# A change to a kernel

A Trainium2 kernel in Tile for eight cores. Each change is traced through the code before it is run; then its result is given, and at the end why.

## The inputs

From the reference program:

~~~python
kernel_name = 'mk_prb_d1_jaxref_r8_7d6433'
~~~

The reference program's inputs, by name, type and shape, before any split over the cores:

~~~text
L0_attn_x: bfloat16 [8, 512, 128]
L0_attn_W_Q: bfloat16 [128, 128]
L0_attn_W_K: bfloat16 [128, 128]
L0_attn_W_V: bfloat16 [128, 128]
L0_attn_W_O: bfloat16 [128, 128]
L0_ffn_Wg: bfloat16 [8, 128]
L0_ffn_W1: bfloat16 [8, 352, 128]
L0_ffn_W2: bfloat16 [8, 128, 352]
L0_ffn_W3: bfloat16 [8, 352, 128]
~~~

## The kernel

This version passes the check below. Lines that stand in the diff are not repeated here, as marked.

~~~python
import math
import numpy as np
from concourse import bass, mybir
from concourse.kernels.custom_comms.mesh import tile_mesh_allgather_device
F32 = mybir.dt.float32
I32 = mybir.dt.int32
BF16 = mybir.dt.bfloat16
AF = mybir.ActivationFunctionType
ALU = mybir.AluOpType
AX = mybir.AxisListType
NT = 4
NH = 16
HD = 8
NG = 4
NE = 8
HID = 352
CAP = 192
CH = [(0, 128), (128, 128), (256, 96)]
ALL8 = ("core_a", "core_b", "hbm")
GROUPS = [list(range(8))]
STAND = 1.3
ISQ = 1.0 / math.sqrt(HD)
def input_shard_spec():
    return {
        "L0_attn_x": (ALL8, None, None),
        "L0_ffn_W1": (ALL8, None, None),
        "L0_ffn_W2": (ALL8, None, None),
        "L0_ffn_W3": (ALL8, None, None),
    }
def rope_table():
    inv = 1.0 / 10000.0 ** (np.arange(0, HD, 2, dtype=np.float32) / HD)
    t = (4 * np.arange(128)[:, None] + np.arange(4)[None, :]).astype(np.float32)
    f = t[:, :, None] * inv[None, None, :].astype(np.float32)
    cos = np.repeat(np.cos(f), 2, axis=-1)
    sin = np.repeat(np.sin(f), 2, axis=-1)
    sin[..., 0::2] *= -1.0
    return np.stack([cos, sin], axis=1).astype(np.float32).reshape(128, 64)
# ... lines 38 to 50 stand in the diff
            return mmp.tile(shape, dt, tag="mm", name=name)
        xt = cp.tile([128, NT, 128], BF16, name="xt")
        nc.sync.dma_start(out=xt[:], in_=x[0].rearrange("(p i) d -> p i d", i=NT))
        wn = cp.tile([128, 4, 128], BF16, name="wn")
        gn = cp.tile([8, 128], BF16, name="gn")
# ... lines 56 to 67 stand in the diff
            nc.sync.dma_start(
                out=en[:, k, 0:2, :], in_=ins[nm][0, 0:256, :].rearrange("(c p) d -> p c d", p=128)
# ... lines 70 to 93 stand in the diff
            out=tri[:], in_=tri[:], compare_op=ALU.is_ge, fill=0.0, base=0,
            pattern=[[1, 128]], channel_multiplier=-1,
        )
        G.affine_select(
# ... lines 98 to 111 stand in the diff
        xT = cp.tile([128, NT, 128], BF16, name="xT")
        S.copy(xT[:], px[:])
        st = cp.tile([128, NT, 6], F32, name="st")
        mv = cp.tile([128, NT, 2], F32, name="mv")
        for i in range(NT):
# ... lines 117 to 194 stand in the diff
            Sn = rtab[:, 1].unsqueeze(2).to_broadcast([128, NT, 8, HD])
            a = wk.tile([128, NT, 8, HD], F32, name="ra")
            b = wk.tile([128, NT, 8, HD], F32, name="rb")
            q = wk.tile([128, NT, 8, HD], F32, name="rq")
            E.tensor_tensor(b[:, :, :, 0::2], P[:, :, :, 1::2], Sn[:, :, :, 0::2], op=ALU.mult)
# ... lines 200 to 391 stand in the diff
                    sc[:, jj, :],
                    lhsT=QT[g][32 * j : 32 * j + 25, 1, kc * 128 : kc * 128 + 128],
# ... lines 394 to 463 stand in the diff
        )
        nc.sync.dma_start(
            out=out[:, :, :].rearrange("b (p i) d -> p b (i d)", i=NT), in_=full[:]
        )
~~~

## The check

Each version is built for the chip and then run in the instruction-level simulator with its race detector on. The run must end, and the outputs must be finite and agree with the reference within bounds. A version can fail by a data race, a semaphore race, a deadlock, NaN or inf, wrong values, a read of memory that it has not written, or a refusal by the build. The simulator fills memory that was never written with NaN and refuses most reads of bytes that still belong to an earlier tile. Tile gives a tile its slot at its first write; tiles of one tag take their slots in the order in which the code first writes them, while other ready work may be reordered; a deadlock over slots is found when the kernel is built.

## Change 1, to the kernel above

~~~diff
--- before.py
+++ after.py
@@ -38,13 +38,15 @@
 def kernel(tc, ins, outs):
     nc = tc.nc
     x, out = ins["L0_attn_x"], outs[0]
+    ET_ = mybir.EngineType
     with (
         tc.sbuf_pool(name="c", bufs=1) as cp,
         tc.sbuf_pool(name="w", bufs=2) as wk,
-        tc.sbuf_pool(name="pt", bufs=3) as ptp,
+        tc.sbuf_pool(name="pt", bufs=5) as ptp,
         tc.psum_pool(name="sc", bufs=2) as scp,
         tc.psum_pool(name="av", bufs=1) as avp,
         tc.psum_pool(name="mm", bufs=3) as mmp,
+        tc.manual_schedule(engines={ET_.PE, ET_.Activation, ET_.DVE, ET_.Pool}),
     ):
         V, G, S, T = nc.vector, nc.gpsimd, nc.scalar, nc.tensor
         def mm(shape, dt, name):
@@ -56,12 +58,11 @@
         tab = cp.tile([128, 2, NT, HD], F32, name="tab")
         nc.scalar.dma_start(out=wn[:, 0, :], in_=ins["L0_attn_W_Q"][:, :])
         nc.sync.dma_start(out=wn[:, 1, :], in_=ins["L0_attn_W_K"][:, :])
-        nc.scalar.dma_start(
+        nc.scalar.dma_start(out=wn[:, 2, :], in_=ins["L0_attn_W_V"][:, :])
+        nc.sync.dma_start(
             out=tab[:].rearrange("p a i d -> p (a i d)"), in_=nc.inline_tensor(rope_table(), name="rope")[:, :]
         )
-        nc.sync.dma_start(out=wn[:, 2, :], in_=ins["L0_attn_W_V"][:, :])
         nc.scalar.dma_start(out=gn[:], in_=ins["L0_ffn_Wg"][:, :])
-        nc.sync.dma_start(out=wn[:, 3, :], in_=ins["L0_attn_W_O"][:, :])
         en = cp.tile([128, 2, 3, 128], BF16, name="en")
         e2 = cp.tile([128, HID], BF16, name="e2")
         for k, nm in enumerate(["L0_ffn_W1", "L0_ffn_W3"]):
@@ -70,24 +71,28 @@
             )
             nc.sync.dma_start(out=en[0:96, k, 2, :], in_=ins[nm][0, 256:352, :])
         nc.sync.dma_start(out=e2[:], in_=ins["L0_ffn_W2"][0])
+        nc.sync.dma_start(out=wn[:, 3, :], in_=ins["L0_attn_W_O"][:, :])
         ident = cp.tile([128, 128], BF16, name="ident")
         G.memset(ident[:], 0.0)
         G.affine_select(
             out=ident[:], in_=ident[:], compare_op=ALU.not_equal, fill=1.0, base=0,
             pattern=[[-1, 128]], channel_multiplier=1,
         )
+        warm = cp.tile([128, 1], F32, name="warm")
+        V.memset(warm[:], 0.0)
+        S.activation(warm[:], warm[:], AF.Exp)
         negones = cp.tile([128, 128], BF16, name="negones")
         V.memset(negones[:], -1.0)
-        ones = cp.tile([128, 128], BF16, name="ones")
-        V.memset(ones[:], 1.0)
         qp = [cp.tile([128, NT, 4, 32], BF16, name=f"qp{g}") for g in range(NG)]
         kp = [cp.tile([128, NT, 4, 32], BF16, name=f"kp{g}") for g in range(NG)]
         QT = [cp.tile([128, 2, 512], BF16, name=f"QT{g}") for g in range(NG)]
-        for g in range(NG):
-            V.memset(qp[g][:, :, :, 24:32], 0.0)
-            V.memset(kp[g][:, :, :, 24:32], -1.0)
-        vaug = cp.tile([128, NT, NH, 9], BF16, name="vaug")
-        V.memset(vaug[:, :, :, 8:9], 1.0)
+        vaug = cp.tile([128, NT, NH, 32], BF16, name="vaug")
+        twice = float(np.frombuffer(np.array([0x3F803F80], np.uint32).tobytes(), np.float32)[0])
+        V.memset(kp[0][:, :, :, 24:32], -1.0)
+        V.memset(qp[0][:, :, :, 24:32], 0.0)
+        V.memset(vaug[:, :, :, 8:32].bitcast(F32), twice)
+        mhalf = cp.tile([128, NT], F32, name="mhalf")
+        G.memset(mhalf[:], -0.5)
         tri = cp.tile([128, 128], BF16, name="tri")
         G.memset(tri[:], 1.0)
         G.affine_select(
@@ -98,14 +103,12 @@
             out=tri[:], in_=tri[:], compare_op=ALU.not_equal, fill=-1024.0, base=0,
             pattern=[[-1, 128]], channel_multiplier=1,
         )
-        iota = cp.tile([128, CAP], F32, name="iota")
-        G.iota(iota[:], pattern=[[1, CAP]], base=0, channel_multiplier=0, allow_small_or_imprecise_dtypes=True)
-        iob = cp.tile([128, CAP], BF16, name="iob")
-        G.tensor_copy(iob[:], iota[:])
-        ET = HID * 2 + 3 * 128
-        mine = cp.tile([128, ET], BF16, name="mine")
-        every = cp.tile([128, NE, ET], BF16, name="every")
-        G.memset(mine[96:128, 2 * HID + 256 :], 0.0)
+        A = scp.tile([128, 2, 512], F32, tag="sc", name="A")
+        B = scp.tile([128, 2, 1024], BF16, tag="sc", name="B")
+        pj0 = A[:, 0, 0:256].rearrange("p (i c) -> p i c", i=NT)
+        wb0 = A[:, 0, 256:320]
+        pV = A[:, 1, :].rearrange("p (i c) -> p i c", i=NT)
+        Av = avp.tile([128, 512], F32, tag="av", name="Av")
         px = mm([128, 4, 128], BF16, "px")
         for i in range(NT):
             T.transpose(px[:, i, :], xt[:, i, :], ident[:])
@@ -117,78 +120,70 @@
             V.bn_stats(st[:, i, :], xt[:, i, :])
         for i in range(NT):
             V.bn_aggr(mv[:, i, :], st[:, i, :])
+        rs = cp.tile([128, NT], F32, name="rs")
+        rs2 = cp.tile([128, NT], F32, name="rs2")
+        rs2b = cp.tile([128, NT, 128], BF16, name="rs2b")
+        nmr = cp.tile([128, NT], F32, name="nmr")
+        G.tensor_scalar(rs2[:], mv[:, :, 1], 1e-5, None, op0=ALU.add)
+        G.tensor_tensor(rs[:], rs2[:], mhalf[:], op=ALU.pow)
+        G.tensor_tensor(rs2[:], rs[:], rs[:], op=ALU.mult)
+        G.tensor_copy(rs2b[:], rs2[:].unsqueeze(2).to_broadcast([128, NT, 128]))
+        G.tensor_tensor(nmr[:], mv[:, :, 0], rs[:], op=ALU.mult)
+        G.tensor_scalar(nmr[:], nmr[:], -1.0, None, op0=ALU.mult)
         WT = cp.tile([128, 392], BF16, name="WT")
-        woT = cp.tile([128, 128], BF16, name="woT")
         w4 = WT[:, 0:256].rearrange("p (g k c) -> p g k c", g=4, k=2)
         pw = mm([128, 2, 128], BF16, "pw")
-        T.transpose(pw[:, 0, :], wn[:, 0, :], ident[:])
-        S.copy(w4[:, :, 0, :], pw[:, 0, :].rearrange("p (g c) -> p g c", g=4))
-        T.transpose(pw[:, 1, :], wn[:, 1, :], ident[:])
-        S.copy(w4[:, :, 1, :], pw[:, 1, :].rearrange("p (g c) -> p g c", g=4))
-        hv = cp.tile([128, NT], F32, name="hv")
-        V.tensor_scalar(hv[:], mv[:, :, 1], 1e-5, None, op0=ALU.add)
-        rs = cp.tile([128, NT], F32, name="rs")
-        V.tensor_scalar(rs[:].bitcast(I32), hv[:].bitcast(I32), -0.5, 1597463007.0, op0=ALU.mult, op1=ALU.add)
-        nw = cp.tile([128, NT], F32, name="nw")
-        for _ in range(3):
-            V.tensor_tensor(nw[:], rs[:], rs[:], op=ALU.mult)
-            V.scalar_tensor_tensor(nw[:], nw[:], -0.5, hv[:], op0=ALU.mult, op1=ALU.mult)
-            V.scalar_tensor_tensor(rs[:], nw[:], 1.5, rs[:], op0=ALU.add, op1=ALU.mult)
+        for k in range(2):
+            T.transpose(pw[:, k, :], wn[:, k, :], ident[:])
+            S.copy(w4[:, :, k, :], pw[:, k, :].rearrange("p (g c) -> p g c", g=4))
+        wvc = cp.tile([128, 128], BF16, name="wvc")
+        wvs = cp.tile([128, 1], F32, name="wvs")
         rtab = cp.tile([128, 2, NT, HD], F32, name="rtab")
+        V.tensor_reduce(wvs[:], wn[:, 2, :], axis=AX.X, op=ALU.add)
+        V.tensor_scalar(wvs[:], wvs[:], 1.0 / 128, None, op0=ALU.mult)
+        V.tensor_scalar(wvc[:], wn[:, 2, :], wvs[:, 0:1], None, op0=ALU.subtract)
         V.tensor_tensor(
             rtab[:], tab[:], rs[:].unsqueeze(1).unsqueeze(3).to_broadcast([128, 2, NT, HD]), op=ALU.mult
         )
-        rs2 = cp.tile([128, NT], F32, name="rs2")
-        V.tensor_tensor(rs2[:], rs[:], rs[:], op=ALU.mult)
-        pjs = [scp.tile([128, 2, 512], F32, tag="sc", name=f"pj{k}") for k in range(2)]
-        pj = [pjs[i // 2][:, i % 2, :] for i in range(NT)]
-        wb = avp.tile([128, 512], F32, tag="av", name="wb")
-        wbs = cp.tile([128, 392], F32, name="wbs")
-        pp = cp.tile([128, NT, 392], F32, name="pp")
-        def project(lo, hi):
-            T.matmul(wb[:, lo:hi], lhsT=negones[:], rhs=WT[:, lo:hi], start=True, stop=True)
-            S.copy(wbs[:, lo:hi], wb[:, lo:hi])
-            for i in range(NT):
-                T.matmul(pj[i][:, lo:hi], lhsT=xT[:, i, :], rhs=WT[:, lo:hi], start=True, stop=True)
-        def centre(lo, hi):
-            for i in range(NT):
-                V.scalar_tensor_tensor(
-                    pp[:, i, lo:hi], wbs[:, lo:hi], mv[:, i, 0:1], pj[i][:, lo:hi], op0=ALU.mult, op1=ALU.add
-                )
-        project(0, 64)
-        centre(0, 64)
-        sq = cp.tile([128, NT, 256], F32, name="sq")
+        wbs = cp.tile([128, 264], F32, name="wbs")
+        pp = cp.tile([128, NT, 264], F32, name="pp")
+        T.matmul(wb0, lhsT=negones[:], rhs=WT[:, 0:64], start=True, stop=True)
+        S.copy(wbs[:, 0:64], wb0)
+        for i in range(NT):
+            T.matmul(pj0[:, i, :], lhsT=xT[:, i, :], rhs=WT[:, 0:64], start=True, stop=True)
+        for i in range(NT):
+            V.scalar_tensor_tensor(
+                pp[:, i, 0:64], wbs[:, 0:64], mv[:, i, 0:1], pj0[:, i, :], op0=ALU.mult, op1=ALU.add
+            )
         nq = cp.tile([128, NT, 32], F32, name="nq")
         nk = cp.tile([128, NG, NT, 4], BF16, name="nk")
         zz_ = cp.tile([128, NT, 16], F32, name="zz_")
         zi = cp.tile([128, NT, 16], I32, name="zi")
-        def square(g, n):
-            S.activation(sq[:, :, g * 64 : (g + n) * 64], pp[:, :, g * 64 : (g + n) * 64], AF.Square)
-        def standin(g, n):
-            V.tensor_reduce(
-                nq[:, :, g * 8 : (g + n) * 8],
-                sq[:, :, g * 64 : (g + n) * 64].rearrange("p i (h d) -> p i h d", d=HD),
-                axis=AX.X, op=ALU.add,
+        def norms(g):
+            sq = wk.tile([128, NT, 8, HD], F32, name="sq")
+            P = pp[:, :, g * 64 : g * 64 + 64].rearrange("p i (h d) -> p i h d", h=8)
+            if g == 0:
+                S.activation(sq[:], P, AF.Square)
+            else:
+                G.tensor_tensor(sq[:], P, P, op=ALU.mult)
+            G.tensor_tensor(sq[:, :, :, 0:4], sq[:, :, :, 0:4], sq[:, :, :, 4:8], op=ALU.add)
+            G.tensor_tensor(sq[:, :, :, 0:2], sq[:, :, :, 0:2], sq[:, :, :, 2:4], op=ALU.add)
+            G.tensor_tensor(nk[:, g], sq[:, :, 4:8, 0], sq[:, :, 4:8, 1], op=ALU.add)
+            o = nq[:, :, g * 8 : g * 8 + 4]
+            G.tensor_tensor(o, sq[:, :, 0:4, 0], sq[:, :, 0:4, 1], op=ALU.add)
+            G.tensor_tensor(o, o, rs2[:].unsqueeze(2).to_broadcast([128, NT, 4]), op=ALU.mult)
+        def ksum(g, ps):
+            for i in range(NT):
+                T.matmul(ps, lhsT=rs2b[:, i, :], rhs=nk[:, g, i, :], start=(i == 0), stop=(i == NT - 1))
+        def standin(g, ps):
+            zs = zz_[:, :, g * 4 : g * 4 + 4]
+            zo = zi[:, :, g * 4 : g * 4 + 4]
+            V.scalar_tensor_tensor(
+                zs, nq[:, :, g * 8 : g * 8 + 4], STAND * STAND / 512,
+                ps.unsqueeze(1).to_broadcast([128, NT, 4]), op0=ALU.mult, op1=ALU.mult,
             )
-            V.tensor_tensor(
-                nq[:, :, g * 8 : (g + n) * 8], nq[:, :, g * 8 : (g + n) * 8],
-                rs2[:].unsqueeze(2).to_broadcast([128, NT, 8 * n]), op=ALU.mult,
-            )
-            ps = mm([128, 16], F32, "ps")
-            for gg in range(g, g + n):
-                V.tensor_copy(nk[:, gg], nq[:, :, gg * 8 + 4 : gg * 8 + 8])
-                for i in range(NT):
-                    T.matmul(
-                        ps[:, gg * 4 : gg * 4 + 4], lhsT=ones[:], rhs=nk[:, gg, i, :], start=(i == 0), stop=(i == NT - 1)
-                    )
-                zs = zz_[:, :, gg * 4 : gg * 4 + 4]
-                V.scalar_tensor_tensor(
-                    zs, nq[:, :, gg * 8 : gg * 8 + 4], STAND * STAND / 512,
-                    ps[:, gg * 4 : gg * 4 + 4].unsqueeze(1).to_broadcast([128, NT, 4]), op0=ALU.mult, op1=ALU.mult,
-                )
-                zo = zi[:, :, gg * 4 : gg * 4 + 4]
-                V.tensor_scalar(zo, zs.bitcast(I32), 0.5, 531919360.0, op0=ALU.mult, op1=ALU.add)
-                V.tensor_copy(qp[gg][:, :, :, 24], zo.bitcast(F32))
+            V.tensor_scalar(zo, zs.bitcast(I32), 0.5, 531919360.0, op0=ALU.mult, op1=ALU.add)
+            V.tensor_copy(qp[g][:, :, :, 24], zo.bitcast(F32))
         def rope(g, E):
             P = pp[:, :, g * 64 : g * 64 + 64].rearrange("p i (h d) -> p i h d", h=8)
             C = rtab[:, 0].unsqueeze(2).to_broadcast([128, NT, 8, HD])
@@ -200,192 +195,215 @@
             E.tensor_tensor(b[:, :, :, 1::2], P[:, :, :, 0::2], Sn[:, :, :, 1::2], op=ALU.mult)
             E.tensor_tensor(a[:], P, C, op=ALU.mult)
             E.tensor_tensor(q[:], a[:], b[:], op=ALU.add)
+            D = S.copy if E is V else G.tensor_copy
+            E.tensor_copy(kp[g][:, :, :, 0:8], q[:, :, 4:8, :])
             E.tensor_copy(qp[g][:, :, :, 0:8], q[:, :, 0:4, :])
-            E.tensor_copy(kp[g][:, :, :, 0:8], q[:, :, 4:8, :])
-            D = S.copy if E is V else G.tensor_copy
+            D(kp[g][:, :, :, 8:16], q[:, :, 4:8, :])
             D(qp[g][:, :, :, 16:24], q[:, :, 0:4, :])
-            D(kp[g][:, :, :, 8:16], q[:, :, 4:8, :])
+            E.tensor_tensor(kp[g][:, :, :, 16:24], q[:, :, 4:8, :], kp[g][:, :, :, 0:8], op=ALU.subtract)
             E.tensor_tensor(qp[g][:, :, :, 8:16], q[:, :, 0:4, :], qp[g][:, :, :, 0:8], op=ALU.subtract)
-            E.tensor_tensor(kp[g][:, :, :, 16:24], q[:, :, 4:8, :], kp[g][:, :, :, 0:8], op=ALU.subtract)
-        def flip(g):
-            pq = mm([128, 2, 512], BF16, "pq")
-            for k, src in ((1, kp[g]), (0, qp[g])):
-                for i in range(NT):
-                    T.transpose(
-                        pq[:, k, i * 128 : i * 128 + 128], src[:, i].rearrange("p j c -> p (j c)"), ident[:]
-                    )
-            if g == 0:
-                S.copy(QT[g][:, 1], pq[:, 1])
-                V.tensor_copy(QT[g][:, 0], pq[:, 0])
-            else:
-                V.tensor_copy(QT[g][:], pq[:])
-        square(0, 1)
+        pqs = {}
+        def flip(g, k):
+            if k == 1:
+                pqs[g] = mm([128, 2, 512], BF16, "pq")
+            for i in range(NT):
+                T.transpose(
+                    pqs[g][:, k, i * 128 : i * 128 + 128],
+                    (qp[g], kp[g])[k][:, i].rearrange("p j c -> p (j c)"), ident[:],
+                )
+        pvT = B[:, 1, 512:640]
+        pgT = B[:, 1, 640:648]
+        norms(0)
+        T.transpose(pvT, wvc[:], ident[:])
+        T.transpose(pgT, gn[:], ident[0:8, 0:8])
+        S.copy(WT[:, 264:392], pvT)
+        S.copy(WT[:, 256:264], pgT)
+        for i in range(NT):
+            T.matmul(pV[:, i, :], lhsT=xT[:, i, :], rhs=WT[:, 264:392], start=True, stop=True)
+        wbr = Av[:, 0:200]
+        T.matmul(wbr, lhsT=negones[:], rhs=WT[:, 64:264], start=True, stop=True)
+        S.copy(wbs[:, 64:264], wbr)
+        rest = []
+        for i in range(NT):
+            if i % 2 == 0:
+                r = mm([128, 2, 200], F32, "rest")
+            rest.append(r[:, i % 2, :])
+            T.matmul(rest[i], lhsT=xT[:, i, :], rhs=WT[:, 64:264], start=True, stop=True)
+        ET = HID * 2 + 3 * 128
+        mine = cp.tile([128, ET], BF16, name="mine")
+        every = cp.tile([128, NE, ET], BF16, name="every")
+        pe = [B[:, 0, 0:384], B[:, 0, 384:768], B[:, 1, 0:384]]
+        for k in range(2):
+            for c, (o, n) in enumerate(CH):
+                T.transpose(pe[k][:, o : o + n], en[0:n, k, c, :], ident[0:n, 0:n])
         rope(0, V)
-        standin(0, 1)
-        flip(0)
-        pv = mm([128, 2, 128], BF16, "pv")
-        T.transpose(pv[:, 0, :], wn[:, 2, :], ident[:])
-        T.transpose(pv[:, 1, 0:8], gn[:], ident[0:8, 0:8])
-        S.copy(WT[:, 264:392], pv[:, 0, :])
-        S.copy(WT[:, 256:264], pv[:, 1, 0:8])
-        project(64, 392)
-        centre(64, 392)
-        square(1, 3)
-        G.tensor_tensor(
-            vaug[:, :, :, 0:8], pp[:, :, 264:392].rearrange("p i (h d) -> p i h d", h=NH),
-            rs[:].unsqueeze(2).unsqueeze(3).to_broadcast([128, NT, NH, 8]), op=ALU.mult,
-        )
+        for k in range(2):
+            S.copy(mine[:, k * HID : k * HID + HID], pe[k][:, 0:HID])
+        ps0 = Av[:, 256:260]
+        ksum(0, ps0)
+        standin(0, ps0)
+        flip(0, 1)
+        flip(0, 0)
+        for i in range(NT):
+            S.mul(vaug[:, i, :, 0:8], pV[:, i, :].rearrange("p (h d) -> p h d", h=NH), rs[:, i : i + 1])
+        S.copy(QT[0][:, 1], pqs[0][:, 1])
+        V.tensor_copy(QT[0][:, 0], pqs[0][:, 0])
+        for c, (o, n) in enumerate(CH):
+            T.transpose(pe[2][0:n, c * 128 : c * 128 + 128], e2[:, o : o + n], ident[:])
+        S.copy(mine[:, 2 * HID : 2 * HID + 256], pe[2][:, 0:256])
+        S.copy(mine[0:96, 2 * HID + 256 :], pe[2][0:96, 256:384])
+        G.memset(mine[96:128, 2 * HID + 256 :], 0.0)
+        tile_mesh_allgather_device(tc, every[:], mine[:], "R p f -> S p R f", replica_groups=GROUPS)
+        for g in range(1, NG):
+            G.memset(qp[g][:, :, :, 24:32], 0.0)
+            G.memset(kp[g][:, :, :, 24:32], -1.0)
+        iota = cp.tile([128, CAP], F32, name="iota")
+        G.iota(iota[:], pattern=[[1, CAP]], base=0, channel_multiplier=0, allow_small_or_imprecise_dtypes=True)
+        iob = cp.tile([128, CAP], BF16, name="iob")
+        G.tensor_copy(iob[:], iota[:])
+        ones = cp.tile([128, 128], BF16, name="ones")
+        G.memset(ones[:], 1.0)
+        xn = cp.tile([128, NT, 128], BF16, name="xn")
+        def centre(lo, hi):
+            for i in range(NT):
+                V.scalar_tensor_tensor(
+                    pp[:, i, lo:hi], wbs[:, lo:hi], mv[:, i, 0:1], rest[i][:, lo - 64 : hi - 64],
+                    op0=ALU.mult, op1=ALU.add,
+                )
         lg = cp.tile([128, NT, NE], F32, name="lg")
-        V.tensor_tensor(lg[:], pp[:, :, 256:264], rs[:].unsqueeze(2).to_broadcast([128, NT, NE]), op=ALU.mult)
-        xn = cp.tile([128, NT, 128], BF16, name="xn")
-        def routing1():
-            for i in range(NT):
-                V.tensor_scalar(
-                    xn[:, i, :], xt[:, i, :], mv[:, i, 0:1], rs[:, i : i + 1], op0=ALU.subtract, op1=ALU.mult
-                )
         m8 = cp.tile([128, NT, 8], F32, name="m8")
         sel = cp.tile([128, NT, NE], BF16, name="sel")
         posf = cp.tile([128, NT, NE], F32, name="posf")
         ex = cp.tile([128, NT, NE], F32, name="ex")
         cwb = cp.tile([128, NT, NE], BF16, name="cwb")
-        def routing2():
+        z1 = cp.tile([128, NT], F32, name="z1")
+        z2 = cp.tile([128, NT], F32, name="z2")
+        pos = {}
+        def route_a():
+            V.tensor_tensor(lg[:], pp[:, :, 256:264], rs[:].unsqueeze(2).to_broadcast([128, NT, NE]), op=ALU.mult)
             for i in range(NT):
                 V.max(m8[:, i, :], lg[:, i, :])
             V.tensor_tensor(sel[:], lg[:], m8[:, :, 1:2].to_broadcast([128, NT, NE]), op=ALU.is_ge)
-            pos = mm([128, NT, NE], F32, "pos")
-            T.matmul(pos[:], lhsT=tri[:], rhs=sel[:], start=True, stop=False, skip_group_check=True)
+            V.tensor_tensor(ex[:], lg[:], m8[:, :, 0:1].to_broadcast([128, NT, NE]), op=ALU.subtract)
+        def route_b():
+            p = pos[0] = mm([128, NT, NE], F32, "pos")
+            T.matmul(p[:], lhsT=tri[:], rhs=sel[:], start=True, stop=False, skip_group_check=True)
             for k in range(1, NT):
                 T.matmul(
-                    pos[:, k:NT, :], lhsT=ones[:], rhs=sel[:, 0 : NT - k, :], start=False, stop=(k == NT - 1),
+                    p[:, k:NT, :], lhsT=ones[:], rhs=sel[:, 0 : NT - k, :], start=False, stop=(k == NT - 1),
                     skip_group_check=True,
                 )
-            V.tensor_scalar(posf[:], pos[:], 1024.0, None, op0=ALU.add)
-            V.tensor_tensor(ex[:], lg[:], m8[:, :, 0:1].to_broadcast([128, NT, NE]), op=ALU.subtract)
             S.activation(ex[:], ex[:], AF.Exp)
-        def routing3():
-            z1 = cp.tile([128, NT], F32, name="z1")
-            z2 = cp.tile([128, NT], F32, name="z2")
+        def route_c():
+            V.tensor_scalar(posf[:], pos[0][:], 1024.0, None, op0=ALU.add)
+        def route_d():
             V.tensor_reduce(z1[:], ex[:], axis=AX.X, op=ALU.add)
             V.tensor_tensor(ex[:], sel[:], ex[:], op=ALU.mult)
             V.tensor_reduce(z2[:], ex[:], axis=AX.X, op=ALU.add)
             V.scalar_tensor_tensor(z2[:], z1[:], 1e-20, z2[:], op0=ALU.mult, op1=ALU.add)
             V.reciprocal(z2[:], z2[:])
             V.tensor_tensor(cwb[:], ex[:], z2[:].unsqueeze(2).to_broadcast([128, NT, NE]), op=ALU.mult)
-        def wo():
-            p = mm([128, 128], BF16, "pwo")
-            T.transpose(p[:], wn[:, 3, :], ident[:])
-            V.tensor_copy(woT[:], p[:])
-        def expert_w(k):
-            def f():
-                pe = mm([128, 3, 128], BF16, "pe")
-                for c, (o, n) in enumerate(CH):
-                    T.transpose(pe[:, c, 0:n], en[0:n, k, c, :], ident[0:n, 0:n])
-                V.tensor_copy(mine[:, k * HID : k * HID + HID], pe[:].rearrange("p c n -> p (c n)")[:, 0:HID])
-            return f
-        def expert_w2():
-            pe = mm([128, 3, 128], BF16, "pe2")
-            for c, (o, n) in enumerate(CH):
-                T.transpose(pe[0:n, c, :], e2[:, o : o + n], ident[:])
-            V.tensor_copy(mine[:, 2 * HID : 2 * HID + 256], pe[:, 0:2, :].rearrange("p c n -> p (c n)"))
-            V.tensor_copy(mine[0:96, 2 * HID + 256 :], pe[0:96, 2, :])
-        def gather():
-            tile_mesh_allgather_device(tc, every[:], mine[:], "R p f -> S p R f", replica_groups=GROUPS)
         oh = cp.tile([128, NT, NE, CAP], BF16, name="oh")
         xe = cp.tile([128, 4, 2, CAP], BF16, name="xe")
         ohT = cp.tile([128, 12, 512], BF16, name="ohT")
         cws = cp.tile([128, 4, 3], F32, name="cws")
         ys = cp.tile([128, 12, 128], BF16, name="ys")
-        acc = cp.tile([128, NT, 128], F32, name="acc")
-        hTs = {}
-        def onehot(e):
-            def f():
-                for i in range(NT):
-                    V.tensor_scalar(oh[:, i, e, :], iob[:], posf[:, i, e : e + 1], None, op0=ALU.is_equal)
-            return f
+        woT = cp.tile([128, 128], BF16, name="woT")
+        hTs, hs, us = {}, {}, {}
+        live = {}
+        def onehot(e, E=None):
+            for i in range(NT):
+                (E or V).tensor_scalar(oh[:, i, e, :], iob[:], posf[:, i, e : e + 1], None, op0=ALU.is_equal)
         def ohp(i, p):
             return oh[:, i, 2 * p : 2 * p + 2, :].rearrange("p e s -> p (e s)")
-        def dispatch(p):
-            def f():
-                px_ = mm([128, 2 * CAP], F32, "pxe")
-                for i in range(NT):
-                    T.matmul(px_[:], lhsT=xn[:, i, :], rhs=ohp(i, p), start=(i == 0), stop=(i == NT - 1))
-                V.tensor_copy(xe[:, p].rearrange("p e s -> p (e s)"), px_[:])
-            return f
-        def weights_of_slots():
-            pc_ = mm([128, 4, 3, 2], F32, "pcw")
-            for p in range(4):
+        def dispatch_a(p):
+            live["d", p] = t = mm([128, 2 * CAP], F32, "pxe")
+            for i in range(NT):
+                T.matmul(t[:], lhsT=xn[:, i, :], rhs=ohp(i, p), start=(i == 0), stop=(i == NT - 1))
+        def dispatch_b(p):
+            V.tensor_copy(xe[:, p].rearrange("p e s -> p (e s)"), live.pop(("d", p))[:])
+        def slotw_a(ps):
+            live["c"] = t = mm([128, 4, 3, 2], F32, "pcw")
+            for p in ps:
                 for c in range(3):
                     for i in range(NT):
                         T.matmul(
-                            pc_[:, p, c, :], lhsT=ohp(i, p)[:, c * 128 : c * 128 + 128],
+                            t[:, p, c, :], lhsT=ohp(i, p)[:, c * 128 : c * 128 + 128],
                             rhs=cwb[:, i, 2 * p : 2 * p + 2], start=(i == 0), stop=(i == NT - 1),
                         )
-            V.tensor_scalar(cws[:, :, 0], pc_[:, :, 0, 0], 0.5, None, op0=ALU.mult)
-            V.tensor_scalar(cws[:, :, 2], pc_[:, :, 2, 1], 0.5, None, op0=ALU.mult)
-            V.tensor_scalar(cws[0:64, :, 1], pc_[0:64, :, 1, 0], 0.5, None, op0=ALU.mult)
-            V.tensor_scalar(cws[64:128, :, 1], pc_[64:128, :, 1, 1], 0.5, None, op0=ALU.mult)
-        def turn(ch0):
-            def f():
-                po_ = mm([128, 2, 4, 128], BF16, "poh")
-                for k in range(2):
-                    ch = ch0 + k
-                    for i in range(NT):
-                        T.transpose(po_[:, k, i, :], ohp(i, ch // 3)[:, (ch % 3) * 128 : (ch % 3) * 128 + 128], ident[:])
-                V.tensor_copy(ohT[:, ch0 : ch0 + 2, :], po_[:].rearrange("p k i t -> p k (i t)"))
-            return f
-        def hidden(e, c):
-            def f():
-                o, n = CH[c]
-                if c == 0:
-                    hTs[e] = wk.tile([128, 3, CAP], BF16, name="hT")
-                h = mm([128, 2, CAP], F32, "h")
-                rhs = xe[:, e // 2, e % 2, :]
-                T.matmul(h[0:n, 0, :], lhsT=every[:, e, o : o + n], rhs=rhs, start=True, stop=True)
-                T.matmul(h[0:n, 1, :], lhsT=every[:, e, HID + o : HID + o + n], rhs=rhs, start=True, stop=True)
-                th = wk.tile([128, CAP], BF16, name="th")
-                u = wk.tile([128, CAP], F32, name="u")
-                S.activation(th[0:n, :], h[0:n, 0, :], AF.Tanh, scale=0.5)
-                V.scalar_tensor_tensor(u[0:n, :], th[0:n, :], 1.0, h[0:n, 0, :], op0=ALU.add, op1=ALU.mult)
-                V.tensor_tensor(hTs[e][0:n, c, :], u[0:n, :], h[0:n, 1, :], op=ALU.mult)
-            return f
-        def second(p):
-            def f():
-                y = mm([128, 3, 128], F32, "y")
-                ha, hb = hTs[2 * p], hTs[2 * p + 1]
-                parts = [
-                    (2 * p, ha, 0, 128, 0, 0),
-                    (2 * p, ha, 128, 64, 1, 0),
-                    (2 * p + 1, hb, 0, 64, 1, 64),
-                    (2 * p + 1, hb, 64, 128, 2, 0),
-                ]
-                for e, h, s0, m, slot, pos0 in parts:
-                    for c, (o, n) in enumerate(CH):
-                        T.matmul(
-                            y[pos0 : pos0 + m, slot, :], lhsT=h[0:n, c, s0 : s0 + m],
-                            rhs=every[0:n, e, 2 * HID + c * 128 : 2 * HID + c * 128 + 128],
-                            start=(c == 0), stop=(c == 2),
-                        )
-                V.tensor_tensor(
-                    ys[:, 3 * p : 3 * p + 3, :], y[:], cws[:, p, :].unsqueeze(2).to_broadcast([128, 3, 128]), op=ALU.mult
+        def slotw_b(ps):
+            t = live.pop("c")
+            r = slice(ps[0], ps[-1] + 1)
+            V.tensor_scalar(cws[:, r, 0], t[:, r, 0, 0], 0.5, None, op0=ALU.mult)
+            V.tensor_scalar(cws[:, r, 2], t[:, r, 2, 1], 0.5, None, op0=ALU.mult)
+            V.tensor_scalar(cws[0:64, r, 1], t[0:64, r, 1, 0], 0.5, None, op0=ALU.mult)
+            V.tensor_scalar(cws[64:128, r, 1], t[64:128, r, 1, 1], 0.5, None, op0=ALU.mult)
+        def turn_a(c0):
+            live["t", c0] = t = mm([128, 2, 4, 128], BF16, "poh")
+            for k in range(2):
+                ch = c0 + k
+                for i in range(NT):
+                    T.transpose(t[:, k, i, :], ohp(i, ch // 3)[:, (ch % 3) * 128 : (ch % 3) * 128 + 128], ident[:])
+        def turn_b(c0):
+            V.tensor_copy(ohT[:, c0 : c0 + 2, :], live.pop(("t", c0))[:].rearrange("p k i t -> p k (i t)"))
+        def wo_a():
+            live["w"] = t = mm([128, 128], BF16, "pwo")
+            T.transpose(t[:], wn[:, 3, :], ident[:])
+        def wo_b():
+            V.tensor_copy(woT[:], live.pop("w")[:])
+        def hid_a(e, c):
+            o, n = CH[c]
+            if c == 0:
+                hTs[e] = wk.tile([128, 3, CAP], BF16, name="hT", bufs=3)
+            h = hs[e, c] = mm([128, 2, CAP], F32, "h")
+            rhs = xe[:, e // 2, e % 2, :]
+            T.matmul(h[0:n, 0, :], lhsT=every[:, e, o : o + n], rhs=rhs, start=True, stop=True)
+            T.matmul(h[0:n, 1, :], lhsT=every[:, e, HID + o : HID + o + n], rhs=rhs, start=True, stop=True)
+        def hid_b(e, c):
+            o, n = CH[c]
+            th = us[e, c] = wk.tile([128, CAP], BF16, name="th", bufs=3)
+            S.activation(th[0:n, :], hs[e, c][0:n, 0, :], AF.Tanh, scale=0.5)
+        def hid_c(e, c):
+            o, n = CH[c]
+            th, h = us.pop((e, c)), hs.pop((e, c))
+            u = wk.tile([128, CAP], F32, name="u")
+            V.scalar_tensor_tensor(u[0:n, :], th[0:n, :], 1.0, h[0:n, 0, :], op0=ALU.add, op1=ALU.mult)
+            V.tensor_tensor(hTs[e][0:n, c, :], u[0:n, :], h[0:n, 1, :], op=ALU.mult)
+        def second_a(p):
+            live["y", p] = y = mm([128, 3, 128], F32, "y")
+            ha, hb = hTs[2 * p], hTs[2 * p + 1]
+            parts = [
+                (2 * p, ha, 0, 128, 0, 0),
+                (2 * p, ha, 128, 64, 1, 0),
+                (2 * p + 1, hb, 0, 64, 1, 64),
+                (2 * p + 1, hb, 64, 128, 2, 0),
+            ]
+            for e, h, s0, m, slot, pos0 in parts:
+                for c, (o, n) in enumerate(CH):
+                    T.matmul(
+                        y[pos0 : pos0 + m, slot, :], lhsT=h[0:n, c, s0 : s0 + m],
+                        rhs=every[0:n, e, 2 * HID + c * 128 : 2 * HID + c * 128 + 128],
+                        start=(c == 0), stop=(c == 2),
+                    )
+        def second_b(p):
+            V.tensor_tensor(
+                ys[:, 3 * p : 3 * p + 3, :], live.pop(("y", p))[:],
+                cws[:, p, :].unsqueeze(2).to_broadcast([128, 3, 128]), op=ALU.mult,
+            )
+        def combine(i, chs):
+            if "o" not in live:
+                live["o"] = mm([128, NT, 128], F32, "po")
+            for ch in chs:
+                T.matmul(
+                    live["o"][:, i, :], lhsT=ohT[:, ch, i * 128 : i * 128 + 128], rhs=ys[:, ch, :],
+                    start=(i == 0 and ch == 0), stop=False, skip_group_check=True,
                 )
-            return f
-        def combine():
-            po_ = mm([128, NT, 128], F32, "pcomb")
-            for i in range(NT):
-                for ch in range(12):
-                    T.matmul(
-                        po_[:, i, :], lhsT=ohT[:, ch, i * 128 : i * 128 + 128], rhs=ys[:, ch, :],
-                        start=(ch == 0), stop=(ch == 11),
-                    )
-            V.tensor_tensor(acc[:], po_[:], xt[:], op=ALU.add)
         ctx = cp.tile([128, NT, 128], BF16, name="ctx")
         steps = [(g, kc, pr) for g in range(NG) for kc in range(NT) for pr in range(2)]
-        scs = {}
-        avs = {}
+        scs, avs, pts, avb, avT = {}, {}, {}, {}, {}
         def scores(s):
             g, kc, pr = steps[s]
-            sc = scp.tile([128, 2, 512], F32, tag="sc", name="sc")
-            scs[s] = sc
+            sc = scs[s] = scp.tile([128, 2, 512], F32, tag="sc", name="sc")
             for jj in range(2):
                 j = pr * 2 + jj
                 T.matmul(
@@ -394,70 +412,126 @@
                     rhs=QT[g][32 * j : 32 * j + 25, 0, :],
                     start=True, stop=True, tile_position=(32 * j, 0),
                 )
-        pts = {}
         def expo(s):
-            pt = ptp.tile([128, 2, 512], BF16, name="pt")
-            pts[s] = pt
+            pt = pts[s] = ptp.tile([128, 2, 512], BF16, name="pt")
             S.activation(pt[:], scs.pop(s)[:], AF.Exp, scale=ISQ)
         def values(s):
-            g, kc, pr = steps[s]
-            if kc == 0 and pr == 0:
+            g, kc, _ = steps[s]
+            if kc == 0:
                 avs[g] = avp.tile([128, 512], F32, tag="av", name="avt")
-            av = avs[g][:, 0:144].rearrange("p (i j d) -> p i j d", i=NT, j=4)
-            pt = pts.pop(s)
-            for jj in range(2):
-                j = pr * 2 + jj
-                for qt in range(NT):
-                    T.matmul(
-                        av[:, qt, j, :], lhsT=pt[:, jj, qt * 128 : qt * 128 + 128], rhs=vaug[:, kc, g * 4 + j, :],
-                        start=(kc == 0 and j == 0 and qt == 0), stop=(kc == NT - 1 and j == 3 and qt == NT - 1),
-                        skip_group_check=True,
-                    )
-            if kc == NT - 1 and pr == 1:
-                rc = wk.tile([128, NT, 4], F32, name="rc")
-                V.reciprocal(rc[:], av[:, :, :, 8])
-                V.tensor_tensor(
-                    ctx[:].rearrange("p i (h d) -> p i h d", h=NH)[:, :, g * 4 : g * 4 + 4, :],
-                    av[:, :, :, 0:8], rc[:].unsqueeze(3).to_broadcast([128, NT, 4, 8]), op=ALU.mult,
+            a, b = pts.pop(s - 1), pts.pop(s)
+            for j in range(4):
+                T.matmul(
+                    avs[g][32 * j : 32 * j + 32, :], lhsT=vaug[:, kc, g * 4 + j, :], rhs=(a, b)[j // 2][:, j % 2, :],
+                    start=(kc == 0), stop=(kc == NT - 1), tile_position=(0, 32 * j), skip_group_check=True,
                 )
-        items = [expert_w(0), expert_w(1), expert_w2, gather, routing1, routing2,
-                 lambda: (standin(1, 3), rope(1, G), flip(1)), routing3]
-        later = {10: lambda: (rope(2, G), flip(2)), 17: lambda: (rope(3, G), flip(3))}
+        def norm_a(g):
+            avb[g] = wk.tile([128, NT, 128], BF16, name="avb")
+            V.tensor_copy(avb[g][:].rearrange("p i q -> p (i q)"), avs[g][:])
+        def norm_b(g):
+            avT[g] = mm([128, NT, 4, 32], BF16, "avT")
+            for i in range(NT):
+                T.transpose(avT[g][:, i].rearrange("p j c -> p (j c)"), avb[g][:, i, :], ident[:])
+        def norm_c(g):
+            rc = wk.tile([128, NT, 4], F32, name="rc")
+            V.reciprocal(rc[:], avT[g][:, :, :, 8])
+            V.tensor_tensor(
+                ctx[:].rearrange("p i (h d) -> p i h d", h=NH)[:, :, g * 4 : g * 4 + 4, :],
+                avT[g][:, :, :, 0:8], rc[:].unsqueeze(3).to_broadcast([128, NT, 4, 8]), op=ALU.mult,
+            )
+        plan = {s: [] for s in range(-1, 33)}
+        def at(s, f, *a):
+            plan[s].append(lambda: f(*a))
+        for i in range(NT):
+            at(-1, lambda i=i: S.activation(
+                xn[:, i, :], xt[:, i, :], AF.Identity, bias=nmr[:, i : i + 1], scale=rs[:, i : i + 1]))
+        at(-1, centre, 64, 128)
+        at(0, norms, 1)
+        at(0, rope, 1, G)
+        at(0, centre, 128, 264)
+        at(1, route_a)
+        at(2, route_b)
+        at(2, route_c)
+        at(3, route_d)
+        psg = {}
+        def k_a(g):
+            psg[g] = mm([128, 4], F32, "ps")[:]
+            ksum(g, psg[g])
+            flip(g, 1)
+        def k_c(g):
+            flip(g, 0)
+            V.tensor_copy(QT[g][:, 1], pqs[g][:, 1])
+        for g, s in ((1, 3), (2, 10), (3, 18)):
+            if g > 1:
+                at(s - 7, norms, g)
+                at(s - 7, rope, g, G)
+            at(s, k_a, g)
+            at(s, lambda g=g: standin(g, psg[g]))
+            at(s + 1, k_c, g)
+            at(s + 2, lambda g=g: V.tensor_copy(QT[g][:, 0], pqs[g][:, 0]))
+        for k, e in enumerate(range(6)):
+            at(3 + k // 2 * 2 + k % 2, onehot, e)
+        at(12, onehot, 6, G)
+        at(12, onehot, 7, G)
+        for p, s in ((0, 5), (1, 7), (2, 9), (3, 21)):
+            at(s, dispatch_a, p)
+            at(s + 1, dispatch_b, p)
+        for c0, s in ((0, 6), (2, 8), (4, 10), (6, 11), (8, 22), (10, 23)):
+            at(s, turn_a, c0)
+            at(s + 1, turn_b, c0)
+        at(9, slotw_a, [0, 1, 2])
+        at(10, slotw_b, [0, 1, 2])
+        at(23, slotw_a, [3])
+        at(24, slotw_b, [3])
+        at(9, wo_a)
+        at(10, wo_b)
+        hid = [(e, c) for e in range(NE) for c in range(3)]
+        for k, (e, c) in enumerate(hid):
+            s = 9 + k * 20 // 24
+            at(s, hid_a, e, c)
+            at(s + 1, hid_b, e, c)
+            at(s + 1, hid_c, e, c)
+        first = {p: 9 + (6 * p + 5) * 20 // 24 + 2 for p in range(4)}
         for p in range(4):
-            items += [onehot(2 * p), onehot(2 * p + 1), dispatch(p)]
-            if p == 3:
-                items += [weights_of_slots]
-        for p in range(4):
-            for e in (2 * p, 2 * p + 1):
-                items += [hidden(e, c) for c in range(3)]
-            items += [second(p)]
-            items += [turn(ch) for ch in ((0, 2) if p == 0 else (4,) if p == 1 else (6, 8) if p == 2 else (10,))]
-        items += [wo, combine]
+            at(first[p], second_a, p)
+            at(first[p] + 1, second_b, p)
+        for g in range(NG - 1):
+            s = g * 8 + 7
+            at(s, norm_a, g)
+            at(s + 1, norm_b, g)
+            at(s + 2, norm_c, g)
+        def run(s):
+            for f in plan[s]:
+                f()
         scores(0)
         scores(1)
-        n = len(items)
-        done = 0
+        run(-1)
         for s in range(32):
             expo(s)
             if s + 2 < 32:
                 scores(s + 2)
-            values(s)
-            if s in later:
-                later[s]()
-            want = min(n, (s + 1) * n // 30 + 2)
-            while done < want:
-                items[done]()
-                done += 1
+            if s % 2 == 1:
+                values(s)
+            run(s)
+        run(32)
+        g = NG - 1
+        norm_a(g)
+        for i in range(NT):
+            combine(i, range(12))
+        norm_b(g)
+        norm_c(g)
         pc = mm([128, 4, 128], BF16, "pc")
         for i in range(NT):
             T.transpose(pc[:, i, :], ctx[:, i, :], ident[:])
         ctxT = cp.tile([128, NT, 128], BF16, name="ctxT")
         V.tensor_copy(ctxT[:], pc[:])
-        po = mm([128, NT, 128], F32, "po")
-        for i in range(NT):
-            T.matmul(po[:, i, :], lhsT=ctxT[:, i, :], rhs=woT[:], start=True, stop=True)
+        for i in range(NT):
+            T.matmul(
+                live["o"][:, i, :], lhsT=ctxT[:, i, :], rhs=woT[:], start=False, stop=(i == NT - 1),
+                skip_group_check=True,
+            )
         fin = cp.tile([128, NT, 128], BF16, name="fin")
-        V.tensor_tensor(fin[:], po[:], acc[:], op=ALU.add)
+        V.tensor_tensor(fin[:], live["o"][:], xt[:], op=ALU.add)
         full = cp.tile([128, 8, NT * 128], BF16, name="full")
         tile_mesh_allgather_device(
             tc, full[:], fin[:].rearrange("p i d -> p (i d)"), "R p f -> S p R f", replica_groups=GROUPS
~~~

### Trace

1. Hunks in order.
 - Scope: `ptp` goes to bufs=5; `tc.manual_schedule` covers PE, Activation, DVE and Pool. `mmp` stays at bufs=3.
 - Loads: `wn`, `tab` and `gn` change queue; `wn[:, 3]` moves last.
 - Constants: `warm`, `mhalf`, `vaug` widened to 32, `twice`; the `ones`/`iota`/`mine` setup moves.
 - Setup PSUM: `A`, `B` (tag sc), `Av` (tag av), slices `pj0`, `wb0`, `pV`, `pe`, `pvT`, `pgT`, `wbr`, `ps0`.
 - Statistics: `rs` by `ALU.pow` on Pool; `rs2b`, `nmr`, `wvc`.
 - Norms, stand-in, rope, and flip split by k.
 - Expert weights and gather move ahead of the loop.
 - `plan` and `at` replace `items`; the tail accumulates `woT` into `live["o"]`.

2. PSUM total. `scp`: 2 slots of 4 KiB, 4 banks. `avp`: 1 bank. `mmp`: 3 slots, the largest tile 2 KiB, 3 banks. Eight banks of 2 KiB is the whole per-partition PSUM. `rest` is 2*200*4 = 1600 bytes and fits one bank. So it fits, with exactly three mm slots.

3. Setup operands. `twice` has bits 0x3F803F80, two bf16 ones, written to `vaug[:, :, :, 8:32]` as 12 fp32 words, 4-byte aligned. Columns 0:8 are written by the four `S.mul`, so all 32 are written before `values`. The Pool ops on `mv`, `rs`, `nk`, `sq` touch SBUF only. `kp[0]`, `qp[0]` columns 24:32 are set by V; g = 1..3 by `G.memset` before rope and flip. These accesses close.

4. Setup banks. `wb0` and `pj0` share a bank with start=True, but each is a single finished matmul, and clearing bits keeps data, as the Trainium skill's PSUM page states. `ps0` accumulates in the `Av` bank after `wbr` is complete, and no other start intervenes. `pe[2]` is read as 0:256 on all partitions and 256:384 on 0:96; transposes wrote exactly those. `A` and `B` have their last readers in code before `scores(0)` and `scores(1)`. No fault here.

5. `values` and norm. At odd s, `pts.pop(s - 1), pts.pop(s)` gives the two pairs. Four matmuls write partitions 32j..32j+31 of one bank, start at kc == 0, which clears only that quadrant. All 128 partitions are written before `norm_a` copies them. `avT[..., 8]` is the ones column. Row 8 is the denominator, as wanted.

6. Question: does the mm tag of three slots survive the plan under fixed engine order? Early tiles: px and pw are drained at once; r0 and r1 live until `centre` at steps -1 and 0; pq0 makes three live and is drained before the loop. `pos` is written and read at step 2. At step 3, `k_a(1)` takes ps and pq1; `standin(1)` reads ps straight after. pq1 is drained at step 5, before `dispatch_a(0)`. Steps 5 to 7 hold at most two.

7. Steps 8 and 9. Step 8: `dispatch_b(1)`, `turn_a(2)` takes poh2, `norm_b(0)` takes avT. Step 9 in insertion order: `dispatch_a(2)` takes pxe2, making three live; `turn_b(2)` frees poh2; `slotw_a([0,1,2])` takes pcw, three live again; `wo_a` needs a slot for pwo. Then `hid_a(0,0)` and `hid_a(0,1)` (9 + 0*20//24 = 9 and 9 + 20//24 = 9) need one each. Last comes `norm_c(0)`.

8. Is `wo_a` stuck? PE waits for a slot, but DVE has its own stream. Its next work after `turn_b(2)` is `norm_c(0)`, whose avT PE wrote at step 8. DVE runs it, avT is freed and `wo_a` proceeds. A code-order count of four live tiles is thus not by itself a hang. The mm slots now hold pxe2, pcw, pwo.

9. `hid_a(0,0)` next on PE writes h through `mm([128, 2, CAP], F32, "h")` and needs one of those three. Their readers are `dispatch_b(2)` at s+1 = 10, `slotw_b` at 10 and `wo_b` at 10, all DVE. What precedes them on DVE? `plan[10]` is filled in the order of the `at` calls, and the loop `for g, s in ((1, 3), (2, 10), (3, 18))` runs before the dispatch, slotw and wo calls. So `plan[10]` begins `k_a(2)`, `standin(2)`, then `dispatch_b(2)`, `turn_a(4)`, `slotw_b`, `wo_b`.

10. `standin(2)` starts with `V.scalar_tensor_tensor(... ps.unsqueeze(1) ...)`, reading `psg[2]`. That is allocated and written by `ksum` in `k_a(2)`, a PE job of step 10, after `hid_a(0,0)` and `hid_a(0,1)` of step 9. Chain: `hid_a(0,0)` waits for a slot; the slot waits for `dispatch_b(2)`, `slotw_b` or `wo_b`; each sits behind `standin(2)` on DVE; `standin(2)` waits for `k_a(2)`; `k_a(2)` sits behind `hid_a(0,0)` on PE. That is a cycle.

11. Can anything open it? ACT and Pool read none of pxe2, pcw, pwo. `T.matmul` of h is the tile's first write, and first writes of a tag keep code order, so ps of `k_a(2)` cannot take a slot ahead of h. The only escape is DVE moving `dispatch_b(2)` ahead of `standin(2)`; `tc.manual_schedule` names DVE and PE, whose plain meaning is that code order is kept there. The first pass of the same pattern (g = 1, step 3) had no such load, so it is met first at step 9/10.

12. Remaining places, briefly. In the tail, `combine` takes po, `norm_b(3)` avT, and pc a third slot. `live["o"]` has one start, at i = 0 and ch = 0; later columns find cleared bits and overwrite first, then accumulate, ending with the `woT` matmuls. `cws` is fully written by the two `slotw_b` calls.

13. Weighing. No finite-value or unwritten-read fault emerged. The slot cycle between PE and DVE at steps 9 and 10 holds on every schedule that keeps the listed engines in code order, and would be met when the build assigns slots, ahead of any run. The forecast is a deadlock over the three mm slots.

Verdict before the run: it deadlocks (chance of passing: 13 in 100).

### Result

The version deadlocked.

~~~text
concourse.bass_interp.DeadlockException: Deadlock detected!
Tile h_611 (needed by I-612, InstMatmult from kernel.py::360) is waiting for a slot of tag 'mm' of pool 'mm' (bufs=3); all of that tag's slots are held by pcw_571, pwo_608, pxe_565.
If the tiles on a line above must be live at the same time, raise bufs= for their tag or give some of them another tag.
Core 0, ins I-613, InstMatmult from kernel.py::361 deadlocked waiting for instruction I-612, InstMatmult from kernel.py::360 to start in instruction I-613
Core 0, ins I-615, InstMatmult from kernel.py::360 deadlocked waiting for instruction I-613, InstMatmult from kernel.py::361 to start in instruction I-615
Core 0, ins I-615, InstMatmult from kernel.py::360 deadlocked waiting for instruction I-612, InstMatmult from kernel.py::360 to start in instruction I-615
Core 0, ins I-616, InstMatmult from kernel.py::361 deadlocked waiting for instruction I-612, InstMatmult from kernel.py::360 to start in instruction I-616
Core 0, ins I-623, InstMatmult from kernel.py::409 deadlocked waiting for instruction I-616, InstMatmult from kernel.py::361 to start in instruction I-623
Core 0, ins I-624, InstMatmult from kernel.py::409 deadlocked waiting for instruction I-623, InstMatmult from kernel.py::409 to start in instruction I-624
Core 0, ins I-626, InstMatmult from kernel.py::177 deadlocked waiting for instruction I-624, InstMatmult from kernel.py::409 to start in instruction I-626
Core 0, ins I-626, InstMatmult from kernel.py::177 deadlocked waiting for instruction I-615, InstMatmult from kernel.py::360 to start in instruction I-626
Core 0, ins I-627, InstMatmult from kernel.py::177 deadlocked waiting for instruction I-626, InstMatmult from kernels/tile_own_d
~~~

## Trying a fix

Step 10 found this cycle: `h_611`, needed by I-612, waits while `pcw_571`, `pwo_608` and `pxe_565` hold the three mm slots. The repair must drain `pcw`, `pwo` and each `h` in their own step; draining only the first two leaves both `h` tiles beside `ps` and `pq`.

~~~diff
--- before.py
+++ after.py
@@ -481,15 +481,15 @@
             at(s + 1, turn_b, c0)
         at(9, slotw_a, [0, 1, 2])
-        at(10, slotw_b, [0, 1, 2])
+        at(9, slotw_b, [0, 1, 2])
         at(23, slotw_a, [3])
         at(24, slotw_b, [3])
         at(9, wo_a)
-        at(10, wo_b)
+        at(9, wo_b)
         hid = [(e, c) for e in range(NE) for c in range(3)]
         for k, (e, c) in enumerate(hid):
             s = 9 + k * 20 // 24
             at(s, hid_a, e, c)
-            at(s + 1, hid_b, e, c)
-            at(s + 1, hid_c, e, c)
+            at(s, hid_b, e, c)
+            at(s, hid_c, e, c)
         first = {p: 9 + (6 * p + 5) * 20 // 24 + 2 for p in range(4)}
         for p in range(4):
~~~

In code order no allocation now meets three live mm tiles. Step 9 peaks at `avT`, `pxe` and one transient; step 10 at `pxe`, `ps` and `pq`; later steps stay within three. The three `hT` slots also suffice, since each `second_a` frees a pair in time. The count has no spare slot at steps 9 and 10, and a numerical or race fault may have been hidden, which is the main remaining risk. Chance of passing: 82 in 100.

The patched version passed the check.

The run confirms the `plan` edits as one patch, not each alone; the patched version was not run on a chip. It cures the fault for the check. It gives up the one-step lag before `slotw_b([0, 1, 2])`, `wo_b` and every `hid_b`/`hid_c`. "must drain" is too strong: placing all pending readers, the `hid_c` calls included, at the head of each step's list is another place to mend, since DVE then reaches `dispatch_b(2)`, `slotw_b` and `wo_b` before `standin(2)`. Moving only `wo_a` and `wo_b` later would not be enough, since `pxe`, `pcw` and the first `h` would still hold the three slots when `hid_a(0,1)` needs one.

## Why change 1 failed

The rule comes from the code and the deadlock together: with PE and DVE in `tc.manual_schedule`, code order stands, so a slot's reader must not sit behind work that depends on a later allocation of that tag when that allocation can get no slot until the reader has run. With a slot to spare the same order is harmless: in the patched version `dispatch_b(2)` still sits behind `standin(2)`, but `ps` and `pq` find slots. The original kernel used no manual schedule, and each item allocated and evacuated its tile within one function.

On a chip. The build stops while the instructions are being ordered, so no program exists and nothing reaches a chip.

The trace in hindsight. One detail of step 1 proves false: `gn` stays on the scalar queue; the forecast does not rest on it. Steps 9 and 10 decided the case and hold. Step 8 was needed too: four tiles live in code order, with `avT`, is no hang at `wo_a`, because DVE reaches `norm_c(0)`; `pwo` did get its slot. Step 11 rested on the "plain meaning" of `tc.manual_schedule`, whose code is not printed; the deadlock bears that reading out. Its "only escape" is false as worded: moving `slotw_b` or `wo_b` ahead of `standin(2)` would free a slot for `hid_a(0,0)` as well, and moving `dispatch_b(2)` alone would free only that one, so that `hid_a(0,1)` would wait in the same way. The patched version passed with the same three `mm` slots and the same manual schedule.

To carry over. When a change fixes engine order and splits each PSUM tile's writer from its reader across steps, list each engine's work in emitted order and count the live tiles at each allocation. Where an allocation finds no free slot, check that a reader that frees one can run without first passing work on its engine that depends on that allocation or a later one of the same tag.
